# A change to a kernel

A Trainium2 kernel in raw Bass. Each change is traced through the code before it is run; then its result is given, and at the end why.

## The inputs

From the reference program:

~~~python
kernel_name = 'mk_rec_standalone_d1_rec_r8_88d6e7'
~~~

The reference program's inputs, by name, type and shape:

~~~text
r_visual: float32 [2048, 256]
r_user_id: int32 [2048]
r_hour: int32 [2048]
r_scale: float32 [2048, 1]
r_gender: int32 [2048]
r_age: int32 [2048]
r_attribute: int32 [2048]
L0_rec_user_emb: float32 [125000, 64]
L0_rec_hour_emb: float32 [24, 64]
L0_rec_gender_emb: float32 [2, 64]
L0_rec_age_emb: float32 [8, 64]
L0_rec_attr_emb: float32 [40, 64]
L0_rec_visu_w: float32 [64, 256]
L0_rec_visu_b: float32 [64]
L0_rec_fm_w: float32 [2, 125074]
L0_rec_fm_b: float32 [2]
L0_rec_w1: float32 [512, 384]
L0_rec_b1: float32 [512]
L0_rec_w2: float32 [512, 512]
L0_rec_b2: float32 [512]
L0_rec_w3: float32 [2, 512]
L0_rec_b3: float32 [2]
~~~

## The kernel

This version passes the check below. Parts that the changes do not touch are left out, as marked.

~~~python
import concourse.bass as bass
from concourse import mybir
from contextlib import ExitStack
P = 128
ROWS = 2048
GROUP = 256
TILES_PER_GROUP = GROUP // P
GROUPS = ROWS // GROUP
TILES = ROWS // P
EMB = 64
VIS = 256
HIDDEN = 512
HALF = HIDDEN // 2
KT = HIDDEN // P
FIELD_SIZES = (24, 2, 8, 40)
LOOKUP = sum(FIELD_SIZES)
BIAS_ROWS = 2
ROWS_A = LOOKUP + BIAS_ROWS
ROWS_B = LOOKUP - FIELD_SIZES[0]
USERS = 125000
VOCAB = USERS + LOOKUP
TAB_COLS = 2 * EMB + 4
SMALL = 4
REST_COLS = EMB + SMALL
FM_COLS = TAB_COLS + REST_COLS
ALONE = TILES - 2
FOLD_COLS = 2 * P
EARLY_COLS = FOLD_COLS + 3
VISW_COLS = 2 * EMB + 1
ADDED_TILES = 2
def rec_program(nc, visual, user_ids, lookup_inputs, scale_cols, user_emb, fm_user, hidden1_w, fold_w,
# ... lines 32 to 36 left out
    ALU = mybir.AluOpType
    ACT = mybir.ActivationFunctionType
    ctx = ExitStack()
    with ctx:
        def sb(name, shape, dt=fp32):
            return ctx.enter_context(nc.sbuf_tensor(name, shape, dt))
        def pb(name, shape, dt=fp32):
            return ctx.enter_context(nc.psum_tensor(name, shape, dt))
        def sem(name):
            return ctx.enter_context(nc.semaphore(name))
        def r(ap):
            return ap.bitcast(fp32r)
        ids = sb("ids", [P, TILES], i32)
        lookup_in = sb("lookup_in", [P, GROUPS, 2, GROUP], i32)
        scale_c = sb("scale_c", [P, TILES])
        vis_in = sb("vis_in", [P, GROUPS, 2, GROUP])
        early = sb("early", [P, EARLY_COLS])
        fold_t = early[:, 0:FOLD_COLS].rearrange("p (n r) -> p n r", n=2)
# ... lines 55 to 58 left out
        visw = visw_in[:, 0:2 * EMB].rearrange("p (k d) -> p k d", k=2)
        visb = visw_in[:, 2 * EMB:VISW_COLS]
        ident = sb("ident", [P, P])
        fold_bias = sb("fold_bias", [P, HIDDEN])
        w1_raw = sb("w1_raw", [P, HIDDEN])
# ... lines 64 to 67 left out
        b2_b = out_b[:, 0, :]
        w3_b = out_b[:, 1:3, :]
        warm = sb("warm", [P, HIDDEN], bf16)
        visw_both = sb("visw_both", [P, 2, P])
        visw_lo = visw_both[:, :, 0:EMB]
        visw_hi = visw_both[:, :, EMB:P]
        w1_hi = sb("w1_hi", [P, HIDDEN])
        w1_lo = sb("w1_lo", [P, HIDDEN])
        w2_hi = sb("w2_hi", [P, KT, HIDDEN])
        w2_lo = sb("w2_lo", [P, KT, HIDDEN])
        fold_hi = sb("fold_hi", [P, HIDDEN])
        fold_lo = sb("fold_lo", [P, HIDDEN])
        norm_sink = sb("norm_sink", [ROWS_A, 2, EMB])
        tab_all = sb("tab_all", [P, FM_COLS])
        id_neg = sb("id_neg", [P, 2, TILES])
        id_wrap = sb("id_wrap", [P, 2, TILES])
        emb_idx = sb("emb_idx", [P, TILES], i32)
        fm_idx = sb("fm_idx", [P, TILES], i32)
        user_rows = sb("user_rows", [P, TILES, EMB])
        fm_rows = sb("fm_rows", [P, TILES, 2])
        scale_signed = sb("scale_signed", [P, 2, GROUP])
        scale_part = sb("scale_part", [P, 2, GROUP])
        hot_scaled = sb("hot_scaled", [P, 2, GROUP])
        hot = sb("hot", [P, 2, GROUP])
        vis_hi = sb("vis_hi", [P, 2, 2, GROUP])
        vis_lo = sb("vis_lo", [P, 2, 2, GROUP])
        vis_rest = sb("vis_rest", [P, GROUP])
        xa_hi = sb("xa_hi", [P, 2, GROUP])
        xa_lo = sb("xa_lo", [P, 2, GROUP])
        h_hi = sb("h_hi", [P, 2, KT, GROUP])
        h_lo = sb("h_lo", [P, 2, KT, GROUP])
        face_scaled = sb("face_scaled", [P, 2, TILES_PER_GROUP, EMB])
        fm_sum = sb("fm_sum", [P, TILES, EMB])
        fm_small = sb("fm_small", [P, TILES, SMALL + REST_COLS])
        small = sb("small", [P, TILES, SMALL])
        fm_rest = sb("fm_rest", [P, TILES, EMB])
        fm_total = sb("fm_total", [P, TILES, EMB])
        norm_out = sb("norm_out", [P, TILES, EMB])
        total_out = sb("total_out", [P, TILES, EMB])
        sum_sq = sb("sum_sq", [P, TILES])
        user_norm = sb("user_norm", [P, TILES])
        scale2 = sb("scale2", [P, TILES])
        norms = sb("norms", [P, 4, TILES])
        base_lin = sb("base_lin", [P, TILES, 2])
        base = sb("base", [P, TILES, 2])
        hidden2 = sb("hidden2", [P, ADDED_TILES, HIDDEN])
        dot_sink = sb("dot_sink", [P, 4, HIDDEN])
        w3_diff = sb("w3_diff", [P, HIDDEN])
        mlp = sb("mlp", [P, TILES, 2])
        half_dots = sb("half_dots", [P, 2])
        last_base = sb("last_base", [P, 2])
        logits = sb("logits", [P, ALONE, 2])
        top = sb("top", [P, ALONE])
        shifted = sb("shifted", [P, ALONE, 2])
        expd = sb("expd", [P, TILES, 2])
# ... lines 123 to 127 left out
        ps_xa = pb("ps_xa", [P, 512])
        ps_h = [pb(f"ps_h{j}", [P, 2, GROUP]) for j in range(2)]
        ps_fm = pb("ps_fm", [P, 512])
        ps_l2 = [pb(f"ps_l2_{j}", [P, HIDDEN]) for j in range(4)]
# ... lines 132 to 151 left out
        tables_tanh = sem("tables_tanh")
        fold_done = sem("fold_done")
        fold_hi_done = sem("fold_hi_done")
        fold_lo_done = sem("fold_lo_done")
        w1_hi_done = sem("w1_hi_done")
        w1_lo_done = sem("w1_lo_done")
        w2_hi_done = [sem(f"w2_hi_done{k}") for k in range(KT)]
        w2_lo_done = [sem(f"w2_lo_done{k}") for k in range(KT)]
        tab_signed = sem("tab_signed")
        tab_done = sem("tab_done")
        warm_zeroed = sem("warm_zeroed")
        bias_zeroed = sem("bias_zeroed")
        fold_marked = sem("fold_marked")
        fold_seeded = sem("fold_seeded")
        dots_done = sem("dots_done")
        scale_rounded = sem("scale_rounded")
        scale_merged = sem("scale_merged")
        hots_ready = sem("hots_ready")
        plain_ready = sem("plain_ready")
        visw_hi_done = sem("visw_hi_done")
        visw_lo_done = sem("visw_lo_done")
        vis_hi_done = sem("vis_hi_done")
        vis_lo_done = sem("vis_lo_done")
        vis_ready = sem("vis_ready")
        vis_rest_done = sem("vis_rest_done")
        vis_summed = sem("vis_summed")
        xa_ready = sem("xa_ready")
        xa_hi_done = sem("xa_hi_done")
        xa_lo_done = sem("xa_lo_done")
        h_ready = sem("h_ready")
        first_ready = sem("first_ready")
        first_hi_done = sem("first_hi_done")
        first_lo_done = sem("first_lo_done")
        h_hi_done = sem("h_hi_done")
        h_lo_done = sem("h_lo_done")
        fm_ready = sem("fm_ready")
        fm_face_done = sem("fm_face_done")
        fm_taken = sem("fm_taken")
        l2_ready = sem("l2_ready")
        l2_seeded = sem("l2_seeded")
        user_norm_done = sem("user_norm_done")
        users_added = sem("users_added")
        totals_ready = sem("totals_ready")
        sum_sq_done = sem("sum_sq_done")
        half_done = sem("half_done")
        base_done = sem("base_done")
        logits_shifted = sem("logits_shifted")
        exp_done = sem("exp_done")
        early_logits = sem("early_logits")
        early_top = sem("early_top")
        early_sums = sem("early_sums")
        early_inv = sem("early_inv")
        alone_low = sem("alone_low")
        alone_exp = sem("alone_exp")
        probs_done = sem("probs_done")
        def tiles(g):
            return slice(g * TILES_PER_GROUP, (g + 1) * TILES_PER_GROUP)
        def codes(g):
            return lookup_in[:, g, 0, :]
        def scales(g):
            return lookup_in[:, g, 1, :].bitcast(fp32)
        def fold_bank(half):
            return (ps_fm, ps_l2[2])[half][:, 0:HALF]
        def xa_bank(g):
            return ps_fm if g == 1 else ps_xa
        def inputs_of(g):
            return xa_bank(g)[:, GROUP:2 * GROUP]
        def first_bank(m):
            return ps_h[m][:, 0, :] if m < 2 else ps_l2[3][:, (m - 2) * GROUP:(m - 1) * GROUP]
        def first_part(n):
            return (ps_h[n][:, 0, :], slice(n, n + 1)) if n < 2 else (ps_l2[3][:], slice(2, 4))
        def last_half(half):
            return ps_l2[(3, 0)[half]][:, half * HALF:(half + 1) * HALF]
        block = ctx.enter_context(nc.Block())
        @block.sync
        def _(sp):
            def group_in(g):
                sp.dma_start(vis_in[:, g], visual[:, g]).then_inc(visual_in[g], 16)
                sp.dma_start(lookup_in[:, g], lookup_inputs[:, g]).then_inc(lookups_in[g], 16)
            def w2_chunk(k):
                sp.dma_start(w2_raw[:, k, :], w2[:, k, :]).then_inc(w2_in[k], 16)
            sp.dma_start(ids[:], user_ids).then_inc(ids_in, 16)
            sp.dma_start(early[:], early_in_dram).then_inc(early_in, 16)
            sp.dma_start(fold_w_sb[:], fold_w).then_inc(fold_in, 16)
            sp.dma_start(visw_in[:], visu_w).then_inc(visw_in_done, 16)
            group_in(0)
            sp.dma_start(w1_raw[:], hidden1_w).then_inc(w1_in, 16)
            sp.dma_start(ident[:], identity).then_inc(ident_in, 16)
            sp.dma_start(vis_in[:, 1], visual[:, 1]).then_inc(visual_in[1], 16)
            w2_chunk(0)
            w2_chunk(1)
            w2_chunk(2)
            w2_chunk(3)
            sp.dma_start(lookup_in[:, 1], lookup_inputs[:, 1]).then_inc(lookups_in[1], 16)
# ... lines 246 to 255 left out
        def _(pool):
            def gather_users(lo, hi):
                for t in range(lo, hi):
                    nc.gpsimd.indirect_dma_start(
                        out=user_rows[:, t, :], out_offset=None, in_=user_emb,
                        in_offset=bass.IndirectOffsetOnAxis(ap=emb_idx[:, t:t + 1], axis=0),
                    ).then_inc(user_in[t // TILES_PER_GROUP], 16)
            nc.gpsimd.memset(fold_bias[:], 0.0).then_inc(bias_zeroed, 1)
            pool.wait_ge(emb_idx_ready, 1)
# ... lines 265 to 273 left out
            for g in range(GROUPS):
                pool.wait_ge(user_in[g], 16 * TILES_PER_GROUP)
                pool.wait_ge(fm_face_done, g + 1)
                nc.gpsimd.tensor_tensor(out=fm_rest[:, tiles(g), :], in0=fm_small[:, tiles(g), SMALL:SMALL + EMB],
                                        in1=user_rows[:, tiles(g), :], op=ALU.add).then_inc(users_added, 1)
                pool.wait_ge(users_added, g + 1)
                pool.wait_ge(fm_taken, g + 1)
                nc.gpsimd.tensor_tensor(out=fm_total[:, tiles(g), :], in0=fm_sum[:, tiles(g), :],
                                        in1=fm_rest[:, tiles(g), :], op=ALU.add).then_inc(totals_ready, 1)
            both = lambda x: x.rearrange("p (t a) -> p t a", a=1).to_broadcast([P, ALONE, 2])
            pool.wait_ge(dots_done, ALONE)
            pool.wait_ge(base_done, 1)
            nc.gpsimd.tensor_tensor(out=logits[:], in0=mlp[:, 0:ALONE, :], in1=base[:, 0:ALONE, :],
                                    op=ALU.add).then_inc(early_logits, 1)
            pool.wait_ge(early_top, 1)
            nc.gpsimd.tensor_tensor(out=shifted[:], in0=logits[:], in1=both(top[:]),
                                    op=ALU.subtract).then_inc(logits_shifted, 1)
            pool.wait_ge(exp_done, 1)
            nc.gpsimd.tensor_tensor(out=denom[:, 0:ALONE], in0=expd[:, 0:ALONE, 0], in1=expd[:, 0:ALONE, 1],
                                    op=ALU.add).then_inc(early_sums, 1)
            pool.wait_ge(early_inv, 1)
            nc.gpsimd.tensor_tensor(out=probs[:, 0:ALONE, :], in0=expd[:, 0:ALONE, :], in1=both(inv[:, 0:ALONE]),
                                    op=ALU.mult).then_inc(probs_done, 1)
        @block.scalar
        def _(act):
            def round_scale(g, parity):
                act.wait_ge(lookups_in[g], 16)
                if g >= 2:
                    act.wait_ge(scale_merged, g - 1)
                nc.scalar.activation(scale_signed[:, parity, :].bitcast(fp32r), scales(g), ACT.Copy,
                                     scale=sign_of).then_inc(scale_rounded, 1)
            def visual_hi(g, parity):
                act.wait_ge(visual_in[g], 16)
                nc.scalar.activation(r(vis_hi[:, parity, :, :]), vis_in[:, g], ACT.Copy).then_inc(vis_hi_done, 1)
            def projection_rest(g):
                act.wait_ge(vis_ready, g + 1)
                if g >= 1:
                    act.wait_ge(vis_summed, g)
                nc.scalar.activation(vis_rest[EMB:P, :], xa_bank(g)[0:EMB, 0:GROUP],
                                     ACT.Copy).then_inc(vis_rest_done, 1)
            def inputs_hi(g, parity):
                act.wait_ge(xa_ready, g + 1)
                act.wait_ge(vis_summed, g + 1)
                nc.scalar.activation(r(xa_hi[:, parity, :]), inputs_of(g), ACT.Identity,
                                     bias=visb).then_inc(xa_hi_done, 1)
            def fm_scale(g, parity):
                act.wait_ge(fm_ready, g + 1)
                ps = ps_fm[:, 0:TILES_PER_GROUP * FM_COLS].rearrange("p (t c) -> p t c", c=FM_COLS)
                nc.scalar.activation(fm_small[:, tiles(g), :], ps[:, :, 2 * EMB:FM_COLS], ACT.Copy)
                for t in range(TILES_PER_GROUP):
                    tile = g * TILES_PER_GROUP + t
                    last = nc.scalar.activation(face_scaled[:, parity, t, :], ps[:, t, 0:EMB], ACT.Copy,
                                                scale=scale_c[:, tile:tile + 1])
                last.then_inc(fm_face_done, 1)
            def user_norms(g):
                act.wait_ge(user_in[g], 16 * TILES_PER_GROUP)
                for t in range(g * TILES_PER_GROUP, (g + 1) * TILES_PER_GROUP):
                    last = nc.scalar.activation(norm_out[:, t, :], user_rows[:, t, :], ACT.Square,
                                                accum_out=user_norm[:, t:t + 1])
                last.then_inc(user_norm_done, 1)
            def total_norms(g):
                act.wait_ge(totals_ready, g + 1)
                for t in range(g * TILES_PER_GROUP, (g + 1) * TILES_PER_GROUP):
                    last = nc.scalar.activation(total_out[:, t, :], fm_total[:, t, :], ACT.Square,
                                                accum_out=sum_sq[:, t:t + 1])
                last.then_inc(sum_sq_done, 1)
            def hidden_hi(g, parity, j):
                act.wait_ge(h_ready, (g - 1) * 2 + j + 1)
                nc.scalar.activation(r(h_hi[:, parity, 2 * j:2 * j + 2, :]), ps_h[j][:],
                                     ACT.Relu).then_inc(h_hi_done, 1)
            def first_hi(n):
                bank, ks = first_part(n)
                act.wait_ge(first_ready, n + 1)
                nc.scalar.activation(r(h_hi[:, 0, ks, :]).rearrange("p k r -> p (k r)"), bank,
                                     ACT.Relu).then_inc(first_hi_done, 1)
            def seed(tile):
                if tile >= 4:
                    act.wait_ge(dots_done, tile - 3)
                elif tile == 2:
                    act.wait_ge(fold_lo_done, 2)
                else:
                    act.wait_ge(first_lo_done, 3)
                nc.scalar.activation(ps_l2[tile % 4][:], b2_b, ACT.Copy).then_inc(l2_seeded, 1)
            def fold_half_hi(half):
                act.wait_ge(fold_done, half + 1)
                hc = slice(half * HALF, (half + 1) * HALF)
                nc.scalar.activation(r(fold_hi[:, hc]), fold_bank(half), ACT.Copy).then_inc(fold_hi_done, 1)
            def w2_split(k):
                act.wait_ge(w2_in[k], 16)
                nc.scalar.activation(r(w2_hi[:, k, :]), w2_raw[:, k, :], ACT.Copy).then_inc(w2_hi_done[k], 1)
            act.wait_ge(bias_zeroed, 1)
            nc.scalar.dma_start(fold_bias[LOOKUP:LOOKUP + 1, :], bias1).then_inc(bias_in, 16)
            act.wait_ge(early_in, 16)
            nc.scalar.activation(fold_t[EMB:P, 0, :], fold_t[EMB:P, 0, :], ACT.Tanh)
            nc.scalar.activation(fold_t[:, 1, :], fold_t[:, 1, :], ACT.Tanh).then_inc(tables_tanh, 1)
            act.wait_ge(visw_in_done, 16)
            nc.scalar.activation(r(visw_hi), visw, ACT.Copy).then_inc(visw_hi_done, 1)
            fold_half_hi(0)
            visual_hi(0, 0)
            round_scale(0, 0)
            fold_half_hi(1)
            projection_rest(0)
            act.wait_ge(w1_in, 16)
            nc.scalar.activation(r(w1_hi[:]), w1_raw[:], ACT.Copy).then_inc(w1_hi_done, 1)
            visual_hi(1, 1)
            inputs_hi(0, 0)
# ... lines 380 to 388 left out
            inputs_hi(1, 1)
            act.wait_ge(tab_in, 16)
            nc.scalar.activation(tab[:, 0:EMB], tab[:, 0:EMB], ACT.Tanh).then_inc(act_step, 1)
            act.wait_ge(act_step, 1)
            nc.scalar.activation(norm_sink[:, 0, :], tab[0:ROWS_A, EMB:2 * EMB], ACT.Square,
                                 accum_out=tab[0:ROWS_A, 2 * EMB + 2:2 * EMB + 3])
            nc.scalar.activation(norm_sink[:, 1, :], tab[0:ROWS_A, 0:EMB], ACT.Square,
                                 accum_out=tab[0:ROWS_A, 2 * EMB + 3:2 * EMB + 4]).then_inc(act_step, 1)
            act.wait_ge(act_step, 2)
            nc.scalar.activation(r(tab_all[:, 0:TAB_COLS]), tab[:], ACT.Copy, scale=sign_of).then_inc(tab_signed, 1)
            visual_hi(2, 0)
            act.wait_ge(out_rows_in, 16)
            seed(2)
            hidden_hi(1, 1, 0)
# ... lines 403 to 407 left out
            for g in range(1, GROUPS - 2):
# ... lines 409 to 412 left out
                if g == 1:
                    act.wait_ge(scale_c_in, 16)
                    fm_scale(0, 0)
                else:
# ... lines 417 to 445 left out
            total_norms(GROUPS - 1)
            act.wait_ge(logits_shifted, 1)
            nc.scalar.activation(expd[:, 0:ALONE, :], shifted[:], ACT.Exp).then_inc(exp_done, 1)
            for n in range(2):
                act.wait_ge(alone_low, n + 1)
                nc.scalar.activation(expd[:, ALONE + n, :], negated[:, n, :], ACT.Exp, bias=lowest[:, n:n + 1],
                                     scale=-1.0, accum_out=denom[:, ALONE + n:ALONE + n + 1]).then_inc(alone_exp, 1)
        @block.vector
        def _(dve):
            linked = [0]
            def link(ins):
                linked[0] += 1
                ins.then_inc(dve_step, 1)
                dve.wait_ge(dve_step, linked[0])
            def merge_scale(g, parity):
                dve.wait_ge(scale_rounded, g + 1)
                nc.vector.scalar_tensor_tensor(out=scale_part[:, parity, :], in0=scales(g), scalar=rest_of,
                                               in1=scale_signed[:, parity, :], op0=ALU.mult,
                                               op1=ALU.add).then_inc(scale_merged, 1)
            def plain_hot(g, parity):
                nc.vector.tensor_scalar(r(hot[:, parity, :]), codes(g), code_of, None,
                                        ALU.is_equal).then_inc(plain_ready, 1)
            def scaled_hot(g, parity):
                dve.wait_ge(scale_merged, g + 1)
                nc.vector.scalar_tensor_tensor(out=r(hot_scaled[:, parity, :]), in0=codes(g), scalar=code_of,
                                               in1=scale_part[:, parity, :], op0=ALU.is_equal,
                                               op1=ALU.mult).then_inc(hots_ready, 1)
            def make_hots(g, parity):
                merge_scale(g, parity)
                plain_hot(g, parity)
                scaled_hot(g, parity)
            def visual_lo(g, parity):
                dve.wait_ge(vis_hi_done, g + 1)
                nc.vector.tensor_tensor(r(vis_lo[:, parity, :, :]), vis_in[:, g], vis_hi[:, parity, :, :],
                                        ALU.subtract).then_inc(vis_lo_done, 1)
            def sum_projection(g):
                dve.wait_ge(vis_rest_done, g + 1)
                nc.vector.tensor_tensor(out=inputs_of(g)[EMB:P, :], in0=xa_bank(g)[EMB:P, 0:GROUP],
                                        in1=vis_rest[EMB:P, :], op=ALU.add).then_inc(vis_summed, 1)
            def inputs_lo(g, parity):
                dve.wait_ge(xa_hi_done, g + 1)
                nc.vector.scalar_tensor_tensor(out=r(xa_lo[:, parity, :]), in0=inputs_of(g), scalar=visb,
                                               in1=xa_hi[:, parity, :], op0=ALU.add,
                                               op1=ALU.subtract).then_inc(xa_lo_done, 1)
            def hidden_lo(g, parity, j):
                dve.wait_ge(h_hi_done, (g - 1) * 2 + j + 1)
                nc.vector.scalar_tensor_tensor(out=r(h_lo[:, parity, 2 * j:2 * j + 2, :]), in0=ps_h[j][:],
                                               scalar=0.0, in1=h_hi[:, parity, 2 * j:2 * j + 2, :],
                                               op0=ALU.max, op1=ALU.subtract).then_inc(h_lo_done, 1)
            def first_lo(n):
                bank, ks = first_part(n)
                dve.wait_ge(first_hi_done, n + 1)
                nc.vector.scalar_tensor_tensor(out=r(h_lo[:, 0, ks, :]).rearrange("p k r -> p (k r)"), in0=bank,
                                               scalar=0.0, in1=h_hi[:, 0, ks, :].rearrange("p k r -> p (k r)"),
                                               op0=ALU.max, op1=ALU.subtract).then_inc(first_lo_done, 1)
            def fm_take(g, parity):
                dve.wait_ge(fm_face_done, g + 1)
                ps = ps_fm[:, 0:TILES_PER_GROUP * FM_COLS].rearrange("p (t c) -> p t c", c=FM_COLS)
                nc.vector.tensor_tensor(out=fm_sum[:, tiles(g), :], in0=ps[:, :, EMB:2 * EMB],
                                        in1=face_scaled[:, parity, :, :], op=ALU.add).then_inc(fm_taken, 1)
            def output_dots(tile):
                dve.wait_ge(l2_ready, tile + 1)
                rows = ps_l2[tile % 4][:]
                if tile < ADDED_TILES:
                    link(nc.vector.tensor_tensor(out=hidden2[:, tile, :], in0=rows, in1=b2_b, op=ALU.add))
                    rows = hidden2[:, tile, :]
                nc.vector.scalar_tensor_tensor(
                    out=dot_sink[:, tile % 4, :], in0=rows, scalar=0.0, in1=w3_diff[:], op0=ALU.max, op1=ALU.mult,
                    accum_out=mlp[:, tile, 0:1]).then_inc(dots_done, 1)
            def fold_half_lo(half):
                dve.wait_ge(fold_hi_done, half + 1)
                hc = slice(half * HALF, (half + 1) * HALF)
                nc.vector.tensor_tensor(r(fold_lo[:, hc]), fold_bank(half), fold_hi[:, hc],
                                        ALU.subtract).then_inc(fold_lo_done, 1)
            def w2_rest(k):
                dve.wait_ge(w2_hi_done[k], 1)
                nc.vector.tensor_tensor(r(w2_lo[:, k, :]), w2_raw[:, k, :], w2_hi[:, k, :],
                                        ALU.subtract).then_inc(w2_lo_done[k], 1)
            nc.vector.memset(warm[:], 0.0).then_inc(warm_zeroed, 1)
            nc.vector.memset(mlp[:], 0.0)
            nc.vector.memset(half_dots[:], 0.0)
            dve.wait_ge(ids_in, 16)
            for n, (size, idx, ready) in enumerate(((USERS, emb_idx, emb_idx_ready), (VOCAB, fm_idx, fm_idx_ready))):
                link(nc.vector.tensor_scalar(id_neg[:, n, :], ids[:], 0.0, float(size), ALU.is_lt, ALU.mult))
                link(nc.vector.tensor_tensor(id_wrap[:, n, :], id_neg[:, n, :], ids[:], ALU.add))
                nc.vector.tensor_scalar(idx[:], id_wrap[:, n, :], 0.0, float(size - 1), ALU.max,
                                        ALU.min).then_inc(ready, 1)
# ... lines 533 to 538 left out
            nc.vector.tensor_tensor(r(visw_lo), visw, visw_hi,
                                    ALU.subtract).then_inc(visw_lo_done, 1)
            fold_half_lo(0)
            visual_lo(0, 0)
# ... lines 543 to 546 left out
            dve.wait_ge(w1_hi_done, 1)
            nc.vector.tensor_tensor(r(w1_lo[:]), w1_raw[:], w1_hi[:], ALU.subtract).then_inc(w1_lo_done, 1)
            visual_lo(1, 1)
            inputs_lo(0, 0)
# ... lines 551 to 565 left out
            nc.vector.scalar_tensor_tensor(out=r(tab_all[:, 0:EMB]), in0=tab[:, 0:EMB], scalar=rest_of,
                                           in1=tab_all[:, 0:EMB], op0=ALU.mult, op1=ALU.add).then_inc(tab_done, 1)
            nc.vector.tensor_tensor(r(tab_all[:, TAB_COLS:FM_COLS]), tab[:, EMB:TAB_COLS],
                                    tab_all[:, EMB:TAB_COLS], ALU.subtract).then_inc(tab_done, 1)
            hidden_lo(1, 1, 0)
            hidden_lo(1, 1, 1)
# ... lines 572 to 610 left out
            link(nc.vector.tensor_tensor(small[:], fm_small[:, :, 0:SMALL],
                                         fm_small[:, :, SMALL + EMB:SMALL + REST_COLS], ALU.add))
            nc.vector.tensor_tensor(base_lin[:], small[:, :, 0:2], fm_rows[:], ALU.add)
            dve.wait_ge(user_norm_done, GROUPS)
            link(nc.vector.tensor_tensor(norms[:, 0, :], user_norm[:], small[:, :, 2], ALU.add))
            link(nc.vector.tensor_tensor(norms[:, 1, :], scale2[:], small[:, :, 3], ALU.mult))
            link(nc.vector.tensor_tensor(norms[:, 2, :], norms[:, 0, :], norms[:, 1, :], ALU.add))
            dve.wait_ge(sum_sq_done, GROUPS)
            link(nc.vector.tensor_tensor(norms[:, 3, :], sum_sq[:], norms[:, 2, :], ALU.subtract))
            for j in range(2):
                last = nc.vector.scalar_tensor_tensor(out=base[:, :, j], in0=norms[:, 3, :], scalar=0.5,
                                                      in1=base_lin[:, :, j], op0=ALU.mult, op1=ALU.add)
            last.then_inc(base_done, 1)
            output_dots(TILES - 3)
            def alone_shift(n, added):
                link(nc.vector.scalar_tensor_tensor(out=negated[:, n, :], in0=mlp[:, ALONE + n, :], scalar=-1.0,
                                                    in1=added, op0=ALU.mult, op1=ALU.subtract))
                nc.vector.tensor_tensor(lowest[:, n:n + 1], negated[:, n, 0:1], negated[:, n, 1:2],
                                        ALU.min).then_inc(alone_low, 1)
            def alone_probs(n):
                dve.wait_ge(alone_exp, n + 1)
                link(nc.vector.reciprocal(inv[:, ALONE + n:ALONE + n + 1], denom[:, ALONE + n:ALONE + n + 1]))
                nc.vector.tensor_scalar(probs[:, ALONE + n, :], expd[:, ALONE + n, :],
                                        inv[:, ALONE + n:ALONE + n + 1], None,
                                        ALU.mult).then_inc(probs_done, 1)
# ... lines 636 to 640 left out
            for half in range(2):
                hc = slice(half * HALF, (half + 1) * HALF)
                if half:
                    dve.wait_ge(early_sums, 1)
                    nc.vector.reciprocal(inv[:, 0:ALONE], denom[:, 0:ALONE]).then_inc(early_inv, 1)
                    dve.wait_ge(half_done, 1)
                    link(nc.vector.tensor_tensor(last_base[:], base[:, TILES - 1, :], half_dots[:], ALU.add))
                dve.wait_ge(l2_ready, TILES - 1 + half + 1)
                nc.vector.scalar_tensor_tensor(
                    out=dot_sink[:, 3, hc], in0=last_half(half), scalar=0.0, in1=w3_diff[:, hc],
                    op0=ALU.max, op1=ALU.mult,
                    accum_out=(mlp[:, TILES - 1, 0:1] if half else half_dots[:, 0:1])).then_inc(half_done, 1)
            dve.wait_ge(half_done, 2)
            alone_shift(1, last_base[:])
            alone_probs(0)
            alone_probs(1)
        @block.tensor
        def _(pe):
            def project_hi(g, parity):
                pe.wait_ge(vis_hi_done, g + 1)
                for k in range(2):
                    nc.tensor.matmul(xa_bank(g)[:, 0:GROUP], r(visw_both[:, k, :]), r(vis_hi[:, parity, k, :]),
                                     start=(k == 0), stop=False)
            def project_lo(g, parity):
                pe.wait_ge(vis_lo_done, g + 1)
                for k in range(2):
                    last = nc.tensor.matmul(xa_bank(g)[:, 0:GROUP], r(visw_both[:, k, :]), r(vis_lo[:, parity, k, :]),
                                            start=False, stop=(k == 1))
                last.then_inc(vis_ready, 1)
            def project(g, parity):
                project_hi(g, parity)
                project_lo(g, parity)
            def transpose_users(g):
                pe.wait_ge(user_in[g], 16 * TILES_PER_GROUP)
                pe.wait_ge(vis_rest_done, g + 1)
                for t in range(TILES_PER_GROUP):
                    last = nc.tensor.matmul(inputs_of(g)[0:EMB, t * P:(t + 1) * P],
                                            user_rows[:, g * TILES_PER_GROUP + t, :], ident[:],
                                            start=True, stop=True, is_transpose=True)
                last.then_inc(xa_ready, 1)
            def layer1_tables(m, parity, start=True):
                o = ps_h[m // 2][:, m % 2, :]
                mc = slice(m * P, (m + 1) * P)
                nc.tensor.matmul(o, r(fold_hi[:, mc]), r(hot_scaled[:, parity, :]), start=start, stop=False)
                nc.tensor.matmul(o, r(fold_lo[0:ROWS_A, mc]), r(hot_scaled[0:ROWS_A, parity, :]),
                                 start=False, stop=False)
            def layer1_hi(m, parity):
                o = ps_h[m // 2][:, m % 2, :]
                mc = slice(m * P, (m + 1) * P)
                nc.tensor.matmul(o, r(w1_hi[:, mc]), r(xa_hi[:, parity, :]), start=False, stop=False)
                nc.tensor.matmul(o, r(w1_lo[:, mc]), r(xa_hi[:, parity, :]), start=False, stop=False)
            def layer1_lo(m, parity, stop=True):
                last = nc.tensor.matmul(ps_h[m // 2][:, m % 2, :], r(w1_hi[:, m * P:(m + 1) * P]),
                                        r(xa_lo[:, parity, :]), start=False, stop=stop)
                if m % 2 == 1:
                    last.then_inc(h_ready, 1)
            def layer1(g, parity):
                pe.wait_ge(hots_ready, g + 1)
                pe.wait_ge(xa_lo_done, g + 1)
                for m in range(KT):
                    layer1_tables(m, parity)
                    layer1_hi(m, parity)
                    layer1_lo(m, parity)
            def lookups(g, parity):
                pe.wait_ge(plain_ready, g + 1)
                if g >= 1:
                    pe.wait_ge(fm_taken, g)
                for t in range(TILES_PER_GROUP):
                    o = ps_fm[:, t * FM_COLS:(t + 1) * FM_COLS]
                    h = r(hot[:, parity, t * P:(t + 1) * P])
                    last = nc.tensor.matmul(o, h, r(tab_all[:]), start=True, stop=True)
                last.then_inc(fm_ready, 1)
            def layer2(g, parity, t, users=None):
                tile = 2 * g + t
                if tile >= ADDED_TILES:
                    pe.wait_ge(l2_seeded, tile - ADDED_TILES + 1)
                o = ps_l2[tile % 4][:]
                tc = slice(t * P, (t + 1) * P)
                for k in range(KT):
                    if t == 0 and k % 2 == 0:
                        pe.wait_ge(h_lo_done, (g - 1) * 2 + k // 2 + 1)
                    hi = r(h_hi[:, parity, k, tc])
                    nc.tensor.matmul(o, hi, r(w2_hi[:, k, :]), start=(k == 0 and tile < ADDED_TILES), stop=False,
                                     skip_group_check=True)
                    nc.tensor.matmul(o, hi, r(w2_lo[:, k, :]), start=False, stop=False, skip_group_check=True)
                    last = nc.tensor.matmul(o, r(h_lo[:, parity, k, tc]), r(w2_hi[:, k, :]), start=False,
                                            stop=(k == KT - 1), skip_group_check=True)
                    if k == 0 and users is not None:
                        transpose_users(users)
                last.then_inc(l2_ready, 1)
            def first_layer2():
                for k in range(KT):
                    part = min(k, 2) + 1
                    pe.wait_ge(first_hi_done, part)
                    pe.wait_ge(w2_hi_done[k], 1)
                    for t in range(TILES_PER_GROUP):
                        nc.tensor.matmul(ps_l2[t][:], r(h_hi[:, 0, k, t * P:(t + 1) * P]), r(w2_hi[:, k, :]),
                                         start=(k == 0), stop=False)
                    pe.wait_ge(first_lo_done, part)
                    for t in range(TILES_PER_GROUP):
                        nc.tensor.matmul(ps_l2[t][:], r(h_lo[:, 0, k, t * P:(t + 1) * P]), r(w2_hi[:, k, :]),
                                         start=False, stop=False)
                transpose_users(1)
                for k in range(KT):
                    pe.wait_ge(w2_lo_done[k], 1)
                    for t in range(TILES_PER_GROUP):
                        last = nc.tensor.matmul(ps_l2[t][:], r(h_hi[:, 0, k, t * P:(t + 1) * P]), r(w2_lo[:, k, :]),
                                                start=False, stop=(k == KT - 1))
                        if k == KT - 1:
                            last.then_inc(l2_ready, 1)
            def last_layer2(half):
                pe.wait_ge(l2_seeded, TILES - ADDED_TILES + half)
                hc = slice(half * HALF, (half + 1) * HALF)
                tc = slice(P, 2 * P)
                o = last_half(half)
                for k in range(KT):
                    hi = r(h_hi[:, 1, k, tc])
                    nc.tensor.matmul(o, hi, r(w2_hi[:, k, hc]), start=False, stop=False, skip_group_check=True)
                    nc.tensor.matmul(o, hi, r(w2_lo[:, k, hc]), start=False, stop=False, skip_group_check=True)
                    last = nc.tensor.matmul(o, r(h_lo[:, 1, k, tc]), r(w2_hi[:, k, hc]), start=False,
                                            stop=(k == KT - 1), skip_group_check=True)
                last.then_inc(l2_ready, 1)
            def keep_warm(count, bank):
                for _ in range(count):
                    last = nc.tensor.matmul(bank, warm[:, 0:P], warm[:], start=True, stop=True)
                return last
            pe.wait_ge(warm_zeroed, 1)
            keep_warm(1, ps_fm[:])
            keep_warm(1, ps_l2[2][:]).then_inc(fold_marked, 1)
            keep_warm(8, ps_l2[3][:])
            pe.wait_ge(fold_seeded, 2)
            pe.wait_ge(tables_tanh, 1)
            pe.wait_ge(fold_in, 16)
            for half in range(2):
                hc = slice(half * HALF, (half + 1) * HALF)
                for n in range(2):
                    last = nc.tensor.matmul(fold_bank(half), fold_t[:, n, :], fold_w_sb[:, n, hc], start=False,
                                            stop=(n == 1), skip_group_check=True)
                last.then_inc(fold_done, 1)
            keep_warm(3, ps_l2[0][:])
            pe.wait_ge(visw_lo_done, 1)
            project(0, 0)
            keep_warm(2, ps_l2[0][:])
            pe.wait_ge(hots_ready, 1)
            for m in range(KT):
                pe.wait_ge(fold_lo_done, m // 2 + 1)
                nc.tensor.matmul(first_bank(m), r(fold_hi[:, m * P:(m + 1) * P]), r(hot_scaled[:, 0, :]),
                                 start=(m < 3), stop=False)
                nc.tensor.matmul(first_bank(m), r(fold_lo[0:ROWS_A, m * P:(m + 1) * P]),
                                 r(hot_scaled[0:ROWS_A, 0, :]), start=False, stop=False)
            pe.wait_ge(ident_in, 16)
            transpose_users(0)
            project_hi(1, 1)
            pe.wait_ge(w1_lo_done, 1)
            pe.wait_ge(xa_hi_done, 1)
            for m in range(2):
                nc.tensor.matmul(first_bank(m), r(w1_hi[:, m * P:(m + 1) * P]), r(xa_hi[:, 0, :]), start=False,
# ... lines 798 to 800 left out
            project_lo(1, 1)
            pe.wait_ge(xa_lo_done, 1)
            for m in range(KT):
                if m >= 2:
# ... lines 805 to 810 left out
                if m != 2:
                    last.then_inc(first_ready, 1)
            first_layer2()
            layer1(1, 1)
            project(2, 0)
            for g in range(1, GROUPS - 2):
                parity = g % 2
                layer2(g, parity, 0, users=(2 if g == 1 else None))
                if g == 1:
                    pe.wait_ge(tab_done, 2)
                    lookups(0, 0)
                else:
# ... lines 823 to 837 left out
def kernel(r_visual, r_user_id, r_hour, r_scale, r_gender, r_age, r_attribute, L0_rec_user_emb,
# ... lines 839 to 906 left out
    aps = [nc.dram_tensor(name, a.shape, mybir.dt.from_np(a.dtype), kind="ExternalInput").ap()
           for name, a in arrays.items()]
    out = nc.dram_tensor("out", (P, TILES, 2), mybir.dt.float32, kind="ExternalOutput").ap()
# ... lines 910 to 913 left out
~~~

## The check

Each version is built for the chip and then run in the instruction-level simulator with its race detector on. The run must end, and the outputs must be finite and agree with the reference within bounds. A version can fail by a data race, a semaphore race, a deadlock, NaN or inf, wrong values, a read of memory that it has not written, or a refusal by the build. The simulator fills memory that was never written with NaN and refuses most reads of bytes that still belong to an earlier tile. The race detector takes semaphore waits and drains, with what follows from them, as order. Queue order serves between TensorE's matmuls and transposes, except in the row-tile case below; on another engine it does not order a compute instruction's write after an earlier compute instruction's read, whatever the distance. It also counts as data races, when nothing orders them, two engines on one PSUM bank and 32-partition quadrant, reads included; two matmuls from different row tiles of one tiling mode into one bank and quadrant; and two Pool instructions in which different Q7 cores both read or both write the same 16 partitions, the cores being counted from each operand's start partition. A wait on an engine's compute instruction covers its earlier compute instructions. Most reads of SBUF or PSUM bytes last written under another tensor's name are refused, padding included.

## Change 1, to the kernel above

~~~diff
--- before.py
+++ after.py
@@ -92,6 +92,7 @@
         vis_hi = sb("vis_hi", [P, 2, 2, GROUP])
         vis_lo = sb("vis_lo", [P, 2, 2, GROUP])
         vis_rest = sb("vis_rest", [P, GROUP])
+        vis_sum = sb("vis_sum", [P, GROUP])
         xa_hi = sb("xa_hi", [P, 2, GROUP])
         xa_lo = sb("xa_lo", [P, 2, GROUP])
         h_hi = sb("h_hi", [P, 2, KT, GROUP])
@@ -176,6 +177,7 @@
         vis_rest_done = sem("vis_rest_done")
         vis_summed = sem("vis_summed")
         xa_ready = sem("xa_ready")
+        xa_vis_hi_done = sem("xa_vis_hi_done")
         xa_hi_done = sem("xa_hi_done")
         xa_lo_done = sem("xa_lo_done")
         h_ready = sem("h_ready")
@@ -214,8 +216,10 @@
             return (ps_fm, ps_l2[2])[half][:, 0:HALF]
         def xa_bank(g):
             return ps_fm if g == 1 else ps_xa
-        def inputs_of(g):
-            return xa_bank(g)[:, GROUP:2 * GROUP]
+        def users_of(g):
+            return xa_bank(g)[:, GROUP:GROUP + P]
+        def user_part(x, parity, t):
+            return x[0:EMB, parity, t * P:(t + 1) * P]
         def first_bank(m):
             return ps_h[m][:, 0, :] if m < 2 else ps_l2[3][:, (m - 2) * GROUP:(m - 1) * GROUP]
         def first_part(n):
@@ -312,10 +316,14 @@
                 nc.scalar.activation(vis_rest[EMB:P, :], xa_bank(g)[0:EMB, 0:GROUP],
                                      ACT.Copy).then_inc(vis_rest_done, 1)
             def inputs_hi(g, parity):
+                act.wait_ge(vis_summed, g + 1)
+                nc.scalar.activation(r(xa_hi[EMB:P, parity, :]), vis_sum[EMB:P, :], ACT.Identity,
+                                     bias=visb[EMB:P, :]).then_inc(xa_vis_hi_done, 1)
                 act.wait_ge(xa_ready, g + 1)
-                act.wait_ge(vis_summed, g + 1)
-                nc.scalar.activation(r(xa_hi[:, parity, :]), inputs_of(g), ACT.Identity,
-                                     bias=visb).then_inc(xa_hi_done, 1)
+                for t in range(TILES_PER_GROUP):
+                    last = nc.scalar.activation(r(user_part(xa_hi, parity, t)), users_of(g)[t * EMB:(t + 1) * EMB, :],
+                                                ACT.Copy)
+                last.then_inc(xa_hi_done, 1)
             def fm_scale(g, parity):
                 act.wait_ge(fm_ready, g + 1)
                 ps = ps_fm[:, 0:TILES_PER_GROUP * FM_COLS].rearrange("p (t c) -> p t c", c=FM_COLS)
@@ -480,13 +488,19 @@
                                         ALU.subtract).then_inc(vis_lo_done, 1)
             def sum_projection(g):
                 dve.wait_ge(vis_rest_done, g + 1)
-                nc.vector.tensor_tensor(out=inputs_of(g)[EMB:P, :], in0=xa_bank(g)[EMB:P, 0:GROUP],
+                nc.vector.tensor_tensor(out=vis_sum[EMB:P, :], in0=xa_bank(g)[EMB:P, 0:GROUP],
                                         in1=vis_rest[EMB:P, :], op=ALU.add).then_inc(vis_summed, 1)
             def inputs_lo(g, parity):
+                dve.wait_ge(xa_vis_hi_done, g + 1)
+                nc.vector.scalar_tensor_tensor(out=r(xa_lo[EMB:P, parity, :]), in0=vis_sum[EMB:P, :],
+                                               scalar=visb[EMB:P, :], in1=xa_hi[EMB:P, parity, :], op0=ALU.add,
+                                               op1=ALU.subtract)
                 dve.wait_ge(xa_hi_done, g + 1)
-                nc.vector.scalar_tensor_tensor(out=r(xa_lo[:, parity, :]), in0=inputs_of(g), scalar=visb,
-                                               in1=xa_hi[:, parity, :], op0=ALU.add,
-                                               op1=ALU.subtract).then_inc(xa_lo_done, 1)
+                for t in range(TILES_PER_GROUP):
+                    last = nc.vector.tensor_tensor(r(user_part(xa_lo, parity, t)),
+                                                   users_of(g)[t * EMB:(t + 1) * EMB, :],
+                                                   user_part(xa_hi, parity, t), ALU.subtract)
+                last.then_inc(xa_lo_done, 1)
             def hidden_lo(g, parity, j):
                 dve.wait_ge(h_hi_done, (g - 1) * 2 + j + 1)
                 nc.vector.scalar_tensor_tensor(out=r(h_lo[:, parity, 2 * j:2 * j + 2, :]), in0=ps_h[j][:],
@@ -673,11 +687,8 @@
             def transpose_users(g):
                 pe.wait_ge(user_in[g], 16 * TILES_PER_GROUP)
                 pe.wait_ge(vis_rest_done, g + 1)
-                for t in range(TILES_PER_GROUP):
-                    last = nc.tensor.matmul(inputs_of(g)[0:EMB, t * P:(t + 1) * P],
-                                            user_rows[:, g * TILES_PER_GROUP + t, :], ident[:],
-                                            start=True, stop=True, is_transpose=True)
-                last.then_inc(xa_ready, 1)
+                nc.tensor.matmul(users_of(g), user_rows[:, tiles(g), :].rearrange("p t d -> p (t d)"), ident[:],
+                                 start=True, stop=True, is_transpose=True).then_inc(xa_ready, 1)
             def layer1_tables(m, parity, start=True):
                 o = ps_h[m // 2][:, m % 2, :]
                 mc = slice(m * P, (m + 1) * P)
~~~

### Trace

1. The diff, in order.
- New SBUF tensor `vis_sum` [P, 256] fp32, 1 KiB per partition.
- New semaphore `xa_vis_hi_done`.
- `inputs_of` (columns 256:512 of the xa bank) becomes `users_of` (columns 256:384, all 128 partitions). `user_part` names a [0:64, parity, 128 columns] slice.
- `inputs_hi` splits: visual half from `vis_sum`, then two user pieces from PSUM partitions 0:64 and 64:128. Its waits are reordered.
- `sum_projection` writes SBUF `vis_sum` instead of PSUM.
- `inputs_lo` splits likewise into three instructions.
- `transpose_users` makes one 128-wide transpose instead of two 64-wide ones. Its waits are unchanged.

2. Space and names. `vis_sum` adds 1 KiB per partition; several SBUF declarations are left out, so no total can be formed, and the growth is small. Its rows EMB:P are written by `sum_projection`, and every read uses `vis_sum[EMB:P, :]`. Rows 0:64 are never read. The reads wait `vis_summed, g + 1`, or `xa_vis_hi_done`, which follows it. No unwritten read here.

3. Shapes and values of the transpose. `user_rows[:, tiles(g), :]` is [128, 2, 64], viewed as [128, 128]. The result at partition t*64+d, column p, is `user_rows[p, 2g+t, d]`. So partitions 0:64 hold tile 0 and 64:128 hold tile 1. `user_part(xa_hi, parity, t)` takes `users_of(g)[t*64:(t+1)*64, :]` to columns t*128 onward, which is the old arrangement of 256 columns. The output is 128 fp32 columns within one bank and fp32 in, fp32 out. This fits.

4. Bias. The old user half added `visb[0:64]`; the new one uses `ACT.Copy` without bias. Are those rows zero? The construction of `visw_in` on the host is left out. The new code is equivalent if they are; the printed lines do not settle it.

5. Operands. For t = 1 the `inputs_lo` subtraction reads PSUM at partition 64, SBUF `xa_hi` at partition 0, and writes partition 0. One tensor input is in PSUM, so the two-PSUM-inputs rule in the Trainium skill's page "PSUM — Partial Sum Buffer" is kept. Only one tensor input is in SBUF, so the quadrant hang for two SBUF inputs does not arise. In the visual piece all operands start at partition 64. `sum_projection` reads one PSUM and one SBUF input, both at 64. Legal.

6. Transposition against the sum: who else is on that bank? `transpose_users(g)` waits `user_in[g]` and `vis_rest_done, g + 1`. The second comes from ACT's `projection_rest(g)`, which reads partitions 0:64 of `xa_bank(g)`. DVE's `sum_projection(g)` starts on that same event: `dve.wait_ge(vis_rest_done, g + 1)`, then reads `xa_bank(g)[EMB:P, 0:GROUP]`, partitions 64:128.
Before, the transposes wrote `inputs_of(g)[0:EMB, ...]`, quadrants 0 and 1, while DVE read and wrote quadrants 2 and 3 of the bank. The two could overlap safely. Now `nc.tensor.matmul(users_of(g), ...)` writes partitions 0:128, quadrants 2 and 3 included, of the same 2 KiB bank (columns 0:512 of `ps_xa`, or `ps_fm` for g = 1). The columns differ (256:384 against 0:256), but the "PSUM — Partial Sum Buffer" page of the Trainium skill says disjoint columns of one bank and quadrant still collide.

7. Does any other PE wait cover `vis_summed` at g = 0? PE waits between `project(0, 0)` and the transpose in `transpose_users(0)`: `hots_ready` 1, `fold_lo_done` 1 and 2, `ident_in` 16, `user_in[0]`, `vis_rest_done` 1. PE never waits `vis_summed` in the printed lines. On ACT the order is `fold_half_hi(1)` then `projection_rest(0)`. On DVE, `fold_half_lo(0)`, `visual_lo(0, 0)`, then lines 543 to 546 left out, which hold the scaled hot, `fold_half_lo(1)` and probably `sum_projection(0)`. PE's waits could cover `sum_projection(0)` only if it stood before the hot or fold-low work it waits on. `vis_rest_done` 1 itself needs PE's `project(0, 0)`, which waits only `vis_hi_done`, `vis_lo_done` and earlier items, so an order with the sum first is possible but not shown.

8. The same question for g = 1 and a middle g. `transpose_users(1)` sits in `first_layer2` after `first_lo_done` 3 and `w2_hi_done`; the DVE place of `sum_projection(1)` is in left-out lines 551 to 565. `transpose_users(2)` sits inside `layer2(1, 1, 0)` after k = 0, past `h_lo_done` 1, that is `hidden_lo(1, 1, 0)`; `project(2, 0)` just precedes it, so `vis_ready` 3, `projection_rest(2)` and `sum_projection(2)` come late. DVE runs `hidden_lo(1, 1, 0)` and `hidden_lo(1, 1, 1)` back to back, and after them left-out lines; no printed `sum_projection(2)` precedes `hidden_lo(1, 1, 0)` there. All eight groups would have to be covered by accident. The explicit wait names ACT's read and not DVE's. The suspicion stands.

9. WAR on `xa_hi[EMB:P]`: the visual piece no longer waits `xa_ready`. It waits `vis_summed, g + 1`, which follows `vis_ready`, whose increment is in `project(g)`, issued after `layer1(g - 1)` as in `layer1(1, 1)` then `project(2, 0)`. MATMULs complete in program order, so the g - 2 readers of that parity are finished. Covered.

10. `vis_sum` has a single buffer. ACT's earlier read: `inputs_hi(0, 0)` is on ACT before `inputs_hi(1, 1)`, with `projection_rest(1)` among the left-out lines 380 to 388 between them; a wait on it covers the earlier read. DVE's own read in `inputs_lo(0, 0)` precedes `sum_projection(1)`'s write, and queue order does not order a write after an earlier read on DVE. `vis_rest_done` 2 goes back to `project_lo(1, 1)`, which PE issues before `pe.wait_ge(xa_lo_done, 1)`, so by that path alone it does not cover that read. A `first_lo` wait in between could, since `first_ready` follows `xa_lo_done` 1; its place is left out. For g = 2, `project(2, 0)` follows `layer1(1, 1)`, which waits `xa_lo_done` 2, and covers it. A second possible data race at g = 1.

11. Deadlock and semaphores. `xa_vis_hi_done` rises once per group on ACT, from one engine. ACT's new order, `vis_summed` then `xa_ready`, waits on two producers, neither of which waits for ACT's work behind these waits, so no cycle forms.

12. Weighing. The full-width transpose against DVE's read of quadrants 2 and 3 of the same bank has no printed ordering edge, and both sides start from the same `vis_rest_done` increment. The `vis_sum` reuse at g = 1 is of the same kind and less certain. The bias question would matter only after these. The forecast is a data race, a PSUM bank conflict, reported between `transpose_users` and `sum_projection`; escape would need unseen DVE order to place each sum under some other PE wait.

Verdict before the run: it fails with a data race (chance of passing: 8 in 100).

### Result

The version failed with a data race.

~~~text
PsumBankConflict: PSUM bank conflict (core 0): PE WRITE(ps_xa) and the earlier DVE READ(ps_xa) both use PSUM bank 0, partitions 64-95, and nothing orders them: the earlier instruction is DVE instruction #18 and engine PE is only synchronized with DVE instructions through #17.
Prior Instruction I-559 : DVE TensorTensor wait:S[vis_rest_done]>=1 out=[dt.float32@vis_sum_set+16384:[[256, 64], [1, 256]]] in=[dt.float32@ps_xa_set+32768:[[512, 64], [1, 256]], dt.float32@vis_rest_set+16384:[[256, 64], [1, 256]]] op=AluOpType.add  update:S[vis_summed]++1
Current Instruction I-857 :  PE Matmult wait:S[vis_rest_done]>=1 out=[dt.float32@ps_xa_set+256:[[512, 128], [1, 128]]] in=[dt.float32@ident_set:[[128, 128], [1, 128]], dt.float32@user_rows_set:[[1024, 128], [1, 128]]] start_tensor_calc=True stop_tensor_calc=True is_transpose=True tile_size=(128, 128) tile_position=(0, 0)  update:S[xa_ready]++1
~~~

## Trying a fix

Steps 6 and 7 found this fault: DVE #18, the read of `ps_xa` behind `vis_summed`, and the PE write of 128 partitions both wait only `vis_rest_done` 1. The transpose must wait `vis_summed`. Step 10's `vis_sum` reuse, the same missing order, is closed by a wait on `xa_lo_done`.

~~~diff
--- before.py
+++ after.py
@@ -488,4 +488,6 @@
                                         ALU.subtract).then_inc(vis_lo_done, 1)
             def sum_projection(g):
+                if g >= 1:
+                    dve.wait_ge(xa_lo_done, g)
                 dve.wait_ge(vis_rest_done, g + 1)
                 nc.vector.tensor_tensor(out=vis_sum[EMB:P, :], in0=xa_bank(g)[EMB:P, 0:GROUP],
@@ -687,5 +689,5 @@
             def transpose_users(g):
                 pe.wait_ge(user_in[g], 16 * TILES_PER_GROUP)
-                pe.wait_ge(vis_rest_done, g + 1)
+                pe.wait_ge(vis_summed, g + 1)
                 nc.tensor.matmul(users_of(g), user_rows[:, tiles(g), :].rearrange("p t d -> p (t d)"), ident[:],
                                  start=True, stop=True, is_transpose=True).then_inc(xa_ready, 1)
~~~

`vis_summed` follows DVE's read and, through its own wait on `vis_rest_done`, ACT's read, so all four quadrants are free for the transpose. `xa_lo_done` covers both earlier reads of `vis_sum`. No space is added. The risk is a deadlock if left-out DVE lines put a sum behind work that needs the same group's transpose, which is unlikely. The dropped user bias could still show as wrong values if those rows are not zero. Chance of passing: 82 in 100.

The patched version passed the check.

The pass confirms that a wait on `vis_summed` orders the transpose behind DVE's read; it was not run on a chip. The patch gives up the overlap of transpose and sum. "both wait only `vis_rest_done` 1" is too narrow: PE also waits `user_in[g]`. Calling the `vis_sum` reuse "the same missing order" is wrong in kind: it would be a DVE write to SBUF after DVE's own earlier read, not two engines on one PSUM bank. Whether that order was missing depends on left-out lines, and the `xa_lo_done` wait may add unneeded order.

## Why change 1 failed

Two engines that use one PSUM bank and 32-partition quadrant must be ordered, disjoint columns or not; the rule comes from the PSUM page of the Trainium skill and from the check. Before the change, the quadrant split protected these lines: the transposes wrote partitions 0 to 63 while DVE used 64 to 127. On trn2 an overlap in time raises `PSUM_COLLISION`, and the colliding read mostly returns wrong data.

The trace in hindsight. Step 6 decided it. Step 7 left group 0 open because DVE's order is left out, and the message settles it. Step 8's guess for groups 1 and 2 rests on left-out lines and is not settled by either run.

Step 10's second suspicion, reuse of `vis_sum` at g = 1, is not settled by the printed lines; the patched version adds a wait there. Step 4's doubt about bias rows 0:64 closes for this check's inputs, since the patched version keeps `ACT.Copy` and its outputs agree with the reference within bounds. Step 11 holds for the deadlock question, and the patched version's new waits form no cycle either.

To carry over. When a TensorE write to PSUM is widened to more partitions, list every engine that uses the newly covered bank and quadrants, in any column, and check that each such use is ordered with the write. A wait on the increment of the using instruction or of a later compute instruction of its engine, or on anything that has itself waited for one of these, puts the write after the use; a wait on the event that released the use does not.
